# Separate semaphore for the last unit's probability sums in a fused attention and FFN kernel

A Trainium2 kernel in raw Bass, reviewed for correctness before it was run.

## The reference

~~~python
import numpy as np
import jax
import jax.numpy as jnp
def _softmax(x, axis=-1):
    return jax.nn.softmax(x, axis=axis)
def _gelu(x):
    return jax.nn.gelu(x, approximate=True)
def _silu(x):
    return jax.nn.silu(x)
def _sigmoid(x):
    return jax.nn.sigmoid(x)
def _layernorm(x, axis=-1, eps=1e-05):
    m = jnp.mean(x, axis=axis, keepdims=True)
    v = jnp.var(x, axis=axis, keepdims=True)
    return (x - m) / jnp.sqrt(v + eps)
def _scatter_add(tgt, idx, src, axis=0):
    return tgt.at[idx].add(src)
def _segment_sum(src, seg, n):
    return jax.ops.segment_sum(src, seg, n)
kernel_name = 'mk_prb_d1_jaxref_r8_756402'
def setup_inputs(seed: int=0):
    np.random.seed(seed)
    _w = jnp.asarray
    def _L0_attn_setup():
        import jax, jax.numpy as jnp
        import numpy as np
        HEADS = 16
        KV_HEADS = 8
        DIMS = 64
        IN_DIMS = 128
        B, S = (2, 256)
        def rope(x):
            seq_len, dim = (x.shape[-2], x.shape[-1])
            thetas = 1.0 / 1250 ** (jnp.arange(0, dim, 2) / dim)
            ang = jnp.arange(1, seq_len + 1)[:, None] * thetas[None, :]
            cos, sin = (jnp.cos(ang), jnp.sin(ang))
            xe, xo = (x[..., ::2], x[..., 1::2])
            real = xe * cos - xo * sin
            imag = xe * sin + xo * cos
            return jnp.stack([real, imag], axis=-1).reshape(x.shape)
        key = jax.random.key(seed)
        k1, k2, k3, k4, k5 = jax.random.split(key, 5)
        q = jax.random.normal(k1, (B, S, IN_DIMS), dtype=jnp.float32)
        sd = 1.0 / np.sqrt(IN_DIMS)
        Wq = jax.random.normal(k2, (IN_DIMS, HEADS * DIMS), dtype=jnp.float32) * sd
        Wk = jax.random.normal(k3, (IN_DIMS, KV_HEADS * DIMS), dtype=jnp.float32) * sd
        Wv = jax.random.normal(k4, (IN_DIMS, KV_HEADS * DIMS), dtype=jnp.float32) * sd
        Wo = jax.random.normal(k5, (HEADS * DIMS, IN_DIMS), dtype=jnp.float32) / np.sqrt(HEADS * DIMS)
        return {'q': q, 'Wq': Wq, 'Wk': Wk, 'Wv': Wv, 'Wo': Wo}
    _L0_attn_in = _L0_attn_setup()
    def _L0_ffn_setup():
        import jax, jax.numpy as jnp
        import numpy as np
        DIM = 128
        HIDDEN = 384
        SCALE = 1.0 / 127.0
        def _dequant(w_int, dtype):
            return w_int.astype(dtype) * jnp.asarray(SCALE, dtype)
        key = jax.random.key(seed)
        k_x, k_g, k_u, k_d = jax.random.split(key, 4)
        x = jax.random.normal(k_x, (4, 256, DIM), dtype=jnp.float32)
        w_gate = jax.random.randint(k_g, (HIDDEN, DIM), -127, 128, dtype=jnp.int32)
        w_up = jax.random.randint(k_u, (HIDDEN, DIM), -127, 128, dtype=jnp.int32)
        w_down = jax.random.randint(k_d, (DIM, HIDDEN), -127, 128, dtype=jnp.int32)
        return {'x': x, 'w_gate': w_gate, 'w_up': w_up, 'w_down': w_down}
    _L0_ffn_in = _L0_ffn_setup()
    _d = {'L0_attn_q': _L0_attn_in['q'], 'L0_attn_Wq': _L0_attn_in['Wq'], 'L0_attn_Wk': _L0_attn_in['Wk'], 'L0_attn_Wv': _L0_attn_in['Wv'], 'L0_attn_Wo': _L0_attn_in['Wo'], 'L0_ffn_w_gate': _L0_ffn_in['w_gate'], 'L0_ffn_w_up': _L0_ffn_in['w_up'], 'L0_ffn_w_down': _L0_ffn_in['w_down']}
    _x0 = _d['L0_attn_q']
    _d['L0_attn_q'] = jax.random.normal(jax.random.fold_in(jax.random.key(seed), 1), (4, 1024, 128), dtype=_x0.dtype)
    del _x0
    return _d
def reference(L0_attn_q, L0_attn_Wq, L0_attn_Wk, L0_attn_Wv, L0_attn_Wo, L0_ffn_w_gate, L0_ffn_w_up, L0_ffn_w_down):
    def _L0_attn_ref(q, Wq, Wk, Wv, Wo):
        import jax, jax.numpy as jnp
        import numpy as np
        HEADS = 16
        KV_HEADS = 8
        DIMS = 64
        IN_DIMS = 128
        B, S = (2, 256)
        def rope(x):
            seq_len, dim = (x.shape[-2], x.shape[-1])
            thetas = 1.0 / 1250 ** (jnp.arange(0, dim, 2) / dim)
            ang = jnp.arange(1, seq_len + 1)[:, None] * thetas[None, :]
            cos, sin = (jnp.cos(ang), jnp.sin(ang))
            xe, xo = (x[..., ::2], x[..., 1::2])
            real = xe * cos - xo * sin
            imag = xe * sin + xo * cos
            return jnp.stack([real, imag], axis=-1).reshape(x.shape)
        batch, seq_len, in_dims = q.shape
        kv = q
        xq = rope(q @ Wq)
        xk = rope(kv @ Wk)
        xv = kv @ Wv
        xk = jnp.repeat(xk, 2, axis=-1)
        xv = jnp.repeat(xv, 2, axis=-1)
        xq = xq.reshape(batch, seq_len, HEADS, DIMS).transpose(0, 2, 1, 3)
        xk = xk.reshape(batch, seq_len, HEADS, DIMS).transpose(0, 2, 3, 1)
        xv = xv.reshape(batch, seq_len, HEADS, DIMS).transpose(0, 2, 1, 3)
        scale = (DIMS / HEADS) ** (-0.5)
        scores = jax.nn.softmax(xq @ xk * scale, axis=-1)
        out = (scores @ xv).transpose(0, 2, 1, 3).reshape(batch, seq_len, -1)
        return out @ Wo
    def _L0_ffn_ref(x, w_gate, w_up, w_down):
        import jax, jax.numpy as jnp
        import numpy as np
        DIM = 128
        HIDDEN = 384
        SCALE = 1.0 / 127.0
        def _dequant(w_int, dtype):
            return w_int.astype(dtype) * jnp.asarray(SCALE, dtype)
        wg = _dequant(w_gate, x.dtype)
        wu = _dequant(w_up, x.dtype)
        wd = _dequant(w_down, x.dtype)
        gate = jnp.einsum('bsd,hd->bsh', x, wg)
        up = jnp.einsum('bsd,hd->bsh', x, wu)
        h = jax.nn.silu(gate) * up
        return jnp.einsum('bsh,dh->bsd', h, wd)
    x = L0_attn_q
    xn = _layernorm(x, axis=-1)
    x = x + _L0_attn_ref(xn, L0_attn_Wq, L0_attn_Wk, L0_attn_Wv, L0_attn_Wo) + _L0_ffn_ref(xn, L0_ffn_w_gate, L0_ffn_w_up, L0_ffn_w_down)
    return x
_drawn_inputs = setup_inputs
def setup_inputs(seed=0):
    import zlib
    import numpy as np
    out = dict(_drawn_inputs(seed))
    spreads = {}
    factors = {'L0_attn_Wq': 8.0, 'L0_attn_Wk': 8.0, 'L0_attn_Wv': 8.0, 'L0_attn_Wo': 8.0}
    for name, (base, spread) in spreads.items():
        noise = np.random.default_rng([zlib.crc32(name.encode()), seed]).standard_normal(out[name].shape)
        drawn = base * np.exp(spread * noise) if base else spread * noise
        out[name] = jnp.asarray(drawn.astype(out[name].dtype))
    for name, factor in factors.items():
        out[name] = (out[name] * factor).astype(out[name].dtype)
    return out
~~~

## The kernel before

This version failed with a semaphore race:

~~~text
SemaphoreRace: DVE (I-13953) increments semaphore 165:sum_done from 155 to 156 and is not ordered after Pool (I-14742)'s wait for it >= 154, which can be met by Pool (I-14739) (incremented it to 154) and also by this update: on hardware the wait may pass after either.
~~~

Parts that the change does not touch are left out, as marked.

~~~python
import numpy as np
import concourse.bass as bass
from concourse import mybir
from contextlib import ExitStack
B, S, D = 4, 1024, 128
HEADS, DIMS = 16, 64
E = DIMS // 2
HG = 4
G = HEADS // HG
STEPS = B * G
UNITS = 2 * STEPS
HALF = S // 2
KT = S // 128
QT = HALF // 128
HID = 384
HT = HID // 128
NT = B * S // 128
SPLIT_K = 3 * E
SCORE_K = SPLIT_K + 2
RING = 4
EPS = 1e-5
TILES = HG * QT
PACKS = 2 * (3 * HG + 1)
UNITS_B = UNITS // B
CHUNKS = B * S // HALF
FF = CHUNKS * HT
SCALE = float(np.float32(1.0 / 127.0))
GROUPS = [slice(0, KT), slice(KT, NT)]
TILES_AT = {n: 1 for n in range(5, 5 + TILES)}
PROJECT_AT = {12: 2, 18: 3}
TRANSPOSE_AT = {HT * c - 2: c for c in range(2, CHUNKS)}
NE = HG
INVERT_AFTER = 9
def build(nc, x, tables, w_qkv, wo_even, wo_odd, w_gu, w_down, ident_in, out):
    F32, F32R, I32 = mybir.dt.float32, mybir.dt.float32r, mybir.dt.int32
    ALU, ACT, AX = mybir.AluOpType, mybir.ActivationFunctionType, mybir.AxisListType
    NW = w_qkv.shape[2]
    NB = NW // 128
    xT_dram = nc.dram_tensor("xT_scratch", (128, 2, B * S), F32, kind="Internal").ap()
    w_dram = nc.dram_tensor("w_scratch", (128, G, 2, NW), F32, kind="Internal").ap()
    y_dram = nc.dram_tensor("y_scratch", (128, NT, D), F32, kind="Internal").ap()
    ctx = ExitStack()
    with ctx:
        def keep(name, shape, dt=F32, scope=ctx):
            return scope.enter_context(nc.sbuf_tensor(name, shape, dt))
        def sem(name):
            return ctx.enter_context(nc.semaphore(name))
# ... lines 48 to 61 left out
        o_raw = keep("o_raw", [128, HALF])
        den = keep("den", [128, HALF])
        den_inv = keep("den_inv", [128, QT, HG])
        y_part = keep("y_part", [128, HALF])
        o_norm = keep("o_norm", [128, HALF])
        y_acc = keep("y_acc", [128, KT, D])
        qk_pack = [None, None]
        with ExitStack() as early:
            w_raw = keep("w_raw", [128, G, NB, 128], F32, early)
            wgu_int = keep("wgu_int", [128, 2 * HT, 128], I32, early)
            wdn_int = keep("wdn_int", [128, HT, D], I32, early)
        qk_pack[0] = keep("qk_pack0", [128, 2, 2, HG, HALF], F32R)
        with ExitStack() as early:
            w_split = keep("w_split", [128, G, 2, NB, 128], F32R, early)
            hidden = keep("hidden", [128, HT, HALF], F32, early)
            silu = keep("silu", [128, 2, HALF], F32, early)
            stats = keep("stats", [128, NT, 6], F32, early)
            mean_var = keep("mean_var", [128, NT, 2], F32, early)
            rstd = keep("rstd", [128, 4, NT], F32, early)
        qk_pack[1] = keep("qk_pack1", [128, 2, 2, HG, HALF], F32R)
        with ExitStack() as early:
            xT_hl = keep("xT_hl", [128, 2, B * S], F32R, early)
        prob = keep("prob", [128, RING, HG, HALF])
        with ExitStack() as early:
            x_all = keep("x_all", [128, NT, D], F32, early)
        prob_sum = keep("prob_sum", [128, 2, HG, HALF])
        with ExitStack() as early:
            wgu = keep("wgu", [128, 2, 2 * HT, 128], F32R, early)
            wdn = keep("wdn", [128, HT, D], F32, early)
        prob_pair = keep("prob_pair", [128, HG, HALF])
        xn = [v_sb[min(c // 2, 1)][:, c % 2 * QT:(c % 2 + 1) * QT, :] for c in range(CHUNKS)]
        wgu_f = y_acc[:, 0:2 * HT, :]
        wo_e = o_norm[:].rearrange("p (g d) -> p g d", g=G)
        wo_o = den[:].rearrange("p (g d) -> p g d", g=G)
        y_ffn = [o_raw, y_part, o_norm, den]
        bank_o = ctx.enter_context(nc.psum_tensor("bank_o", [128, 512], F32))
        bank_m = ctx.enter_context(nc.psum_tensor("bank_m", [128, 512], F32))
        bank_s = ctx.enter_context(nc.psum_tensor("bank_s", [128, 2, 512], F32))
        scores = ctx.enter_context(nc.psum_tensor("scores", [128, 4, 512], F32))
        where = [bank_o, bank_s[:, 0, :]] + (CHUNKS - 2) * [scores[:, 2, :]]
        x0_in, x_in, w_in, ffn_in, wo_loaded = sem("x0_in"), sem("x_in"), sem("w_in"), sem("ffn_in"), sem("wo_loaded")
        x0_saved = sem("x0_saved")
        w_saved, xT_saved, wg_in, xb_in, table_in = (sem("w_saved"), sem("xT_saved"), sem("wg_in"),
            sem("xb_in"), sem("table_in"))
        y_saved, y_in = [sem(f"y_saved{n}") for n in range(4)], sem("y_in")
        head_packed, v_packed = [sem(f"head_packed{h}") for h in range(HG)], sem("v_packed")
        packed, max_packed, wo_in, out_done = sem("packed"), sem("max_packed"), sem("wo_in"), sem("out_done")
        stats_done, aggr_done, var_done, sqrt_done = sem("stats_done"), sem("aggr_done"), sem("var_done"), sem("sqrt_done")
        newton, xn_done, xT_ready, xT_hi, xT_lo = sem("newton"), sem("xn_done"), sem("xT_ready"), sem("xT_hi"), sem("xT_lo")
        w_hi, w_lo, filled, gu_f, gu_hi, gu_lo, wo_done = (sem("w_hi"), sem("w_lo"), sem("filled"), sem("gu_f"),
                                                          sem("gu_hi"), sem("gu_lo"), sem("wo_done"))
        gate_ready, up_ready, silu_done, hid_done = sem("gate_ready"), sem("up_ready"), sem("silu_done"), sem("hid_done")
        down_ready, down_read, yf_done, rstd_done = sem("down_ready"), sem("down_read"), sem("yf_done"), sem("rstd_done")
        proj_ready, rope_read, rope_done, hi_done, lo_done, v_staged = (sem("proj_ready"), sem("rope_read"),
            sem("rope_done"), sem("hi_done"), sem("lo_done"), sem("v_staged"))
        max_ready, max_read, max_hi, max_lo, maxT_ready, maxT_read = (sem("max_ready"), sem("max_read"),
            sem("max_hi"), sem("max_lo"), sem("maxT_ready"), sem("maxT_read"))
        score_ready, prob_ready, pv_done, pair_done, sum_done, den_ready = (sem("score_ready"),
            sem("prob_ready"), sem("pv_done"), sem("pair_done"), sem("sum_done"), sem("den_ready"))
        o_read, den_read, denT_ready, inv_done, inv_spread, inv_ready = (sem("o_read"), sem("den_read"),
            sem("denT_ready"), sem("inv_done"), sem("inv_spread"), sem("inv_ready"))
        o_done, y_ready, y_read, y_added = sem("o_done"), sem("y_ready"), sem("y_read"), sem("y_added")
        inv_block, o_block, y_block, out_block = sem("inv_block"), sem("o_block"), sem("y_block"), sem("out_block")
        block = ctx.enter_context(nc.Block())
        def at_least(eng, s, n):
            if isinstance(n, int) and n <= 0:
                return
            eng.wait_ge(s, n)
        LAST = UNITS - 1
        places = [bank_s[:, 0, :], bank_s[:, 1, :]] + [scores[:, c, :] for c in range(4)]
        y_last = scores[:, 0, :]
        def is_first(u):
            return isinstance(u, int) and u == 0
        def pairs_of_steps(body):
            for i in range(STEPS // 2):
                body(i, i == STEPS // 2 - 1)
        def is_second(u):
            return isinstance(u, int) and u <= 1
        def capped(n, most):
            return min(n, most) if isinstance(n, int) else n
        @block.sync
        def _(sp):
            sp.dma_start(x_all[:, 0:KT, :], x[0].rearrange("(n p) d -> p n d", p=128)).then_inc(x0_in, 16)
            sp.dma_start(ident[:], ident_in).then_inc(w_in, 16)
            sp.dma_start(w_raw[:].rearrange("p g c m -> p g (c m)"), w_qkv.rearrange("g p n -> p g n")).then_inc(w_in, 16)
            sp.dma_start(wgu_int[:], w_gu).then_inc(ffn_in, 16)
            sp.dma_start(wdn_int[:], w_down).then_inc(ffn_in, 16)
            sp.dma_start(table[:], tables[0]).then_inc(table_in, 16)
            for b in range(1, B):
                sp.dma_start(x_all[:, b * KT:(b + 1) * KT, :], x[b].rearrange("(n p) d -> p n d", p=128)).then_inc(x_in, 16)
            sp.dma_start(wo_e, wo_even).then_inc(wo_loaded, 16)
            sp.dma_start(wo_o, wo_odd).then_inc(wo_loaded, 16)
            def load_w(g):
                sp.dma_start(w_stage[:].bitcast(F32).rearrange("p a c m -> p a (c m)"),
                             w_dram[:, bass.ds(g, 1), :, :].rearrange("p g a n -> p (g a) n")).then_inc(wg_in, 16)
            def load_x(b):
                sp.dma_start(x_stage[:].bitcast(F32), xT_dram[:, :, bass.ds(b * S, S)]).then_inc(xb_in, 16)
            def load_tables(g):
                sp.dma_start(table[:].rearrange("p t c q -> p (t c q)"),
                             tables[bass.ds(g, 1)].rearrange("g p t c q -> p (g t c q)")).then_inc(table_in, 16)
            def pack_head(n, t, h, done):
                for r, parts in enumerate((slice(0, 3, 2), slice(0, 4, 3), slice(1, 3))):
                    sp.dma_start(qk_pack[n][r * E:(r + 1) * E, :, t, h, :].bitcast(F32),
                                 qk_stage[h * E:(h + 1) * E, parts, t, :].bitcast(F32)).then_inc(done, 16)
            def pack_heads(n, t):
                for h in range(HG):
                    pack_head(n, t, h, packed)
            def pack_v(n, t):
                sp.dma_start(v_sb[n][:, t * QT:(t + 1) * QT, :], v_stage[:, t * QT:(t + 1) * QT, :]).then_inc(packed, 16)
            def pack_max(v, n, t):
                sp.wait_ge(maxT_read, v + 1)
                sp.dma_start(qk_pack[n][SPLIT_K:SCORE_K, 0, t].bitcast(F32).rearrange("r h q -> r (h q)"),
                             max_rows[:]).then_inc(max_packed, 16)
            sp.wait_ge(lo_done, 4)
            sp.wait_ge(w_hi, G)
            sp.wait_ge(w_lo, G)
            sp.wait_ge(gu_f, 2)
            for h in range(HG):
                for t in range(2):
                    pack_head(0, t, h, head_packed[h])
            sp.wait_ge(rope_read, 8)
            load_tables(1)
            sp.wait_ge(v_staged, 2)
            sp.wait_ge(xT_ready, 2)
            for t in range(2):
                sp.dma_start(v_sb[0][:, t * QT:(t + 1) * QT, :], v_stage[:, t * QT:(t + 1) * QT, :]).then_inc(v_packed, 16)
            sp.dma_start(w_dram, w_split[:].rearrange("p g a c m -> p g a (c m)").bitcast(F32)).then_inc(w_saved, 16)
# ... lines 189 to 259 left out
        def _(pe):
# ... lines 261 to 290 left out
            def pv(u, kt, n):
# ... lines 292 to 294 left out
                for h in range(HG):
                    last = mm(bank_o[h * E:(h + 1) * E, :], v_sb[n][:, kt, h * E:(h + 1) * E], prob[:, kt % RING, h, :],
                              start=kt == 0, stop=kt == KT - 1)
                last.then_inc(pv_done, 1)
            def denominators(u, t):
                at_least(pe, y_read, u)
                pe.wait_ge(v_staged, capped(u + 5, UNITS))
                for h in range(HG):
                    mm(bank_m[h * E:(h + 1) * E, :], ones[:], prob[:, (KT - 1) % RING, h, :], start=True, stop=False)
                pe.wait_ge(sum_done, 5 * u + 5)
                for h in range(HG):
                    last = mm(bank_m[h * E:(h + 1) * E, :], ones[:], prob_sum[:, t, h, :], start=False, stop=True)
                last.then_inc(den_ready, 1)
            def transpose_den(u):
# ... lines 309 to 491 left out
                        pv_pair(kt)
                        score(kt, 1)
                        project_chunk(0)
                        score(kt, 2)
                        if do_max:
                            at_least(pe, o_done, u)
                            transpose_max(v)
                        project_chunk(1)
                        score(kt, 3)
                        project_chunk(2)
                    else:
                        project_chunk(3)
                        score(kt, 1)
                        if not last_pair:
                            pe.wait_ge(maxT_read, v + 1)
                            project_v(w, t, blocks=range(QT // 2))
                        score(kt, 2)
                        if not last_pair:
                            project_v(w, t, blocks=range(QT // 2, QT))
                        score(kt, 3)
            def body(i, last_pair):
                for j in range(2):
                    for t in range(2):
                        if 4 * i + 2 * j + t < LAST:
                            slot(i, j, t, last_pair)
            def last_score(k):
                if k < 2:
                    pe.wait_ge(prob_ready, NE * KT * LAST + k - 1)
                elif k < len(places):
                    pe.wait_ge(max_read, TILES * UNITS)
                else:
                    pe.wait_ge(prob_ready, NE * KT * LAST + k - len(places) + 1)
                kt, h = k // HG, k % HG
                mm(places[k % len(places)],
                   qk_pack[1][0:SCORE_K, 1, kt // QT, h, (kt % QT) * 128:(kt % QT + 1) * 128],
                   qk_pack[1][0:SCORE_K, 0, 1, h, :], start=True, stop=True).then_inc(score_ready, 1)
            def last_slot():
                pe.wait_ge(max_packed, 16 * LAST + 16)
                for kt in range(KT):
                    last_score(HG * kt)
                    last_score(HG * kt + 1)
                    if kt == 1:
                        pv(LAST - 1, KT - 2, 1)
                        pv(LAST - 1, KT - 1, 1)
                    elif kt % 2 == 1:
                        pv(LAST, kt - 3, 1)
                        pv(LAST, kt - 2, 1)
                    last_score(HG * kt + 2)
                    last_score(HG * kt + 3)
                    if kt == 1:
                        project_out(LAST - 2, 0, STEPS - 2)
                    elif kt == 2:
                        denominators(LAST - 1, 0)
                    elif kt == 3:
                        transpose_den(LAST - 1)
                    elif kt == 5:
                        transpose_inv(LAST - 1)
            def last_denominators():
                pe.wait_ge(y_read, LAST)
                for n, part in enumerate((prob[:, (KT - 2) % RING], prob_sum[:, 1], prob[:, (KT - 1) % RING])):
                    if n == 0:
                        pe.wait_ge(prob_ready, NE * (KT * LAST + KT - 1))
                    elif n == 1:
                        pe.wait_ge(sum_done, 5 * LAST + 5)
                    else:
                        pe.wait_ge(prob_ready, NE * KT * UNITS)
                    for h in range(HG):
                        last = mm(bank_m[h * E:(h + 1) * E, :], ones[:], part[:, h, :], start=n == 0, stop=n == 2)
                last.then_inc(den_ready, 1)
            def last_out(j):
                pe.wait_ge(o_block, j + 1)
                mm(y_last[:, j * D:(j + 1) * D], o_norm[:, j * 128:(j + 1) * 128], wo_stage[1][:],
                   start=True, stop=True).then_inc(y_block, 1)
            pairs_of_steps(body)
            last_slot()
            project_out(LAST - 1, 1, STEPS - 1)
            pv(LAST, KT - 2, 1)
            last_denominators()
            pv(LAST, KT - 1, 1)
            for j in range(QT):
                last_out(j)
        @block.scalar
        def _(act):
            A = nc.scalar.activation
            def stage_free(s):
                if isinstance(s, int) and s == 1:
                    for h in range(HG):
                        act.wait_ge(head_packed[h], 96)
                    act.wait_ge(v_packed, 32)
                else:
                    at_least(act, packed, 16 * PACKS * (s - 1))
            def round_hi(c, w, t, s):
                act.wait_ge(rope_done, 2 * w + c + 1)
                stage_free(s)
                nc.scalar.copy(qk_stage[:, 2 * c, t, :], rope[:, 2 * c, :]).then_inc(hi_done, 1)
            def stage_v(w, t, s):
                act.wait_ge(proj_ready, 5 * w + 5)
                stage_free(s)
                nc.scalar.copy(v_stage[:, t * QT:(t + 1) * QT, :].rearrange("p n d -> p (n d)"), bank_m[:]).then_inc(v_staged, 1)
            def read_maxT(v):
                act.wait_ge(maxT_ready, v + 1)
                at_least(act, max_packed, 16 * v)
                nc.scalar.copy(max_rows[:], bank_m[0:2 * TILES, 0:128]).then_inc(maxT_read, 1)
            def root(k):
                act.wait_ge(var_done, k + 1)
                A(rstd[:, 1, GROUPS[k]], rstd[:, 0, GROUPS[k]], ACT.Sqrt).then_inc(sqrt_done, 1)
            def round_w(g):
                nc.scalar.copy(w_split[:, g, 0], w_raw[:, g]).then_inc(w_hi, 1)
            def round_x(n):
                act.wait_ge(xT_ready, n + 1)
                nc.scalar.copy(xT_hl[:, 0, n * 512:(n + 1) * 512], where[n][:, :]).then_inc(xT_hi, 1)
            root(0)
            act.wait_ge(w_in, 32)
            round_w(0)
            for n in range(2):
                round_x(n)
            act.wait_ge(gu_f, 1)
            nc.scalar.copy(wgu[:, 0], wgu_f).then_inc(gu_hi, 1)
            for g in range(1, G):
                round_w(g)
            stage_v(0, 0, 0)
            for c in range(2):
                round_hi(c, 0, 0, 0)
            stage_v(1, 1, 0)
            root(1)
            gate_bank = [bank_o, bank_s[:, 0, :]]
            def read_down(c):
# ... lines 619 to 651 left out
                nc.scalar.copy(den[:], bank_m[:]).then_inc(den_read, 1)
            def spread_inv(u):
                act.wait_ge(inv_done, u + 1)
                nc.scalar.copy(den[:].rearrange("p (j h e) -> p j h e", j=QT, h=HG),
                               den_inv[:].unsqueeze(3).to_broadcast([128, QT, HG, E])).then_inc(inv_spread, 1)
            def read_y(u):
                act.wait_ge(y_ready, u + 1)
                at_least(act, y_added, u)
                nc.scalar.copy(y_part[:], bank_m[:]).then_inc(y_read, 1)
            def slot(i, j, t, last_pair):
                u, s = 4 * i + 2 * j + t, 2 * i + j
                first = is_first(u)
                staged = not (last_pair and (j, t) != (0, 0))
                for kt in range(KT):
                    if not (first and kt < RING):
                        act.wait_ge(pv_done, 8 * u + kt - 3)
                        if kt < 2:
                            act.wait_ge(pair_done, u)
                        elif kt == 2:
                            act.wait_ge(sum_done, 5 * u)
                        elif kt == 3:
                            act.wait_ge(den_ready, u)
                        elif kt < 6:
                            act.wait_ge(sum_done, 5 * u + 1)
                        else:
                            act.wait_ge(sum_done, 5 * u + kt - 4)
                    for h in range(HG):
                        act.wait_ge(score_ready, 32 * u + 4 * kt + h + 1)
                        A(prob[:, kt % RING, h, :], bank_s[:, h % 2, :], ACT.Exp).then_inc(prob_ready, 1)
                        if (kt, h) == (0, 2) and not first and staged:
                            stage_v(u + 3, 1 - t, s + 1 + t)
                        elif (kt, h) == (0, 3) and not first:
                            read_o(u - 1)
                        elif (kt, h) == (1, 1) and staged:
                            round_hi(0, u + 3, 1 - t, s + 1 + t)
                        elif (kt, h) == (1, 3) and not is_second(u):
                            read_y(u - 2)
                        elif (kt, h) == (2, 1):
                            if staged:
                                round_hi(1, u + 3, 1 - t, s + 1 + t)
                            if not first:
                                read_den(u - 1)
                        elif (kt, h) == (4, 1) and not first:
                            spread_inv(u - 1)
                        elif (kt, h) == (6, 2) and not (last_pair and j == 1 and t == 1):
                            read_maxT(u + 1)
            def body(i, last_pair):
                for j in range(2):
                    for t in range(2):
                        if 4 * i + 2 * j + t < LAST:
                            slot(i, j, t, last_pair)
            act.wait_ge(x0_saved, 16)
            act.wait_ge(xT_saved, 16 * (B - 1))
            def last_slot():
                for kt in range(KT):
                    act.wait_ge(pv_done, 8 * LAST + kt - 3)
                    if kt < 2:
                        act.wait_ge(pair_done, LAST)
                    elif kt == 2:
                        act.wait_ge(sum_done, 5 * LAST)
                    elif kt == 3:
                        act.wait_ge(den_ready, LAST)
                    elif kt < 6:
                        act.wait_ge(sum_done, 5 * LAST + 1)
                    else:
                        act.wait_ge(sum_done, 5 * LAST + kt - 4)
                    for h in range(HG):
                        k = HG * kt + h
                        act.wait_ge(score_ready, NE * KT * LAST + k + 1)
                        A(prob[:, kt % RING, h, :], places[k % len(places)], ACT.Exp).then_inc(prob_ready, 1)
                        if (kt, h) == (2, 0):
                            read_o(LAST - 1)
                        elif (kt, h) == (2, 2):
                            read_y(LAST - 2)
                        elif (kt, h) == (3, 2):
                            read_den(LAST - 1)
                        elif (kt, h) == (4, 3):
                            spread_inv(LAST - 1)
            pairs_of_steps(body)
            last_slot()
            read_y(LAST - 1)
            read_o(LAST)
        @block.vector
        def _(dve):
            V = nc.vector
            def rotate(w, t, s):
                at_least(dve, lo_done, 2 * w)
                dve.wait_ge(table_in, 16 * (s + 1))
                for k in range(2):
                    dve.wait_ge(proj_ready, 5 * w + 2 * k + 1)
                    V.tensor_tensor(scores[:, 2 * k, :], scores[:, 2 * k, :], table[:, t, 2 * k, :], ALU.mult).then_inc(rope_read, 1)
                    dve.wait_ge(proj_ready, 5 * w + 2 * k + 2)
                    V.tensor_tensor(rope[:, 2 * k + 1, :], scores[:, 2 * k + 1, :], table[:, t, 2 * k + 1, :], ALU.mult).then_inc(rope_read, 1)
                    dve.wait_ge(rope_read, 4 * w + 2 * k + 2)
                    V.tensor_tensor(rope[:, 2 * k, :], scores[:, 2 * k, :], rope[:, 2 * k + 1, :], ALU.add).then_inc(rope_done, 1)
            def reduce_tile(v, m, places=2):
                dve.wait_ge(max_ready, TILES * v + m + 1)
                at = 2 * (m % places)
                V.tensor_reduce(row_max[:, m:m + 1], scores[:, at:at + 2, :].rearrange("p c k -> p (c k)"),
                                axis=AX.X, op=ALU.max).then_inc(max_read, 1)
            def split_max(v):
                dve.wait_ge(max_read, TILES * v + TILES)
                at_least(dve, maxT_ready, v)
                V.tensor_copy(max_hl[:, 0, :].bitcast(F32R), row_max[:]).then_inc(max_hi, 1)
                dve.wait_ge(max_hi, v + 1)
                V.tensor_tensor(max_hl[:, 1, :], row_max[:], max_hl[:, 0, :], ALU.subtract).then_inc(max_lo, 1)
            V.memset(ones[:], 1.0).then_inc(filled, 1)
            def statistics(k):
                tiles = GROUPS[k]
                for n in range(tiles.start, tiles.stop):
                    V.bn_stats(stats[:, n, :], x_all[:, n, :]).then_inc(stats_done, 1)
                for n in range(tiles.start, tiles.stop):
                    dve.wait_ge(stats_done, n + 1)
                    V.bn_aggr(mean_var[:, n, :], stats[:, n, :]).then_inc(aggr_done, 1)
                dve.wait_ge(aggr_done, tiles.stop)
                V.tensor_scalar(rstd[:, 0, tiles], mean_var[:, tiles, 1], EPS, None, ALU.add).then_inc(var_done, 1)
                dve.wait_ge(sqrt_done, k + 1)
                V.reciprocal(rstd[:, 2, tiles], rstd[:, 1, tiles]).then_inc(newton, 1)
                dve.wait_ge(newton, 4 * k + 1)
                V.tensor_tensor(rstd[:, 3, tiles], rstd[:, 2, tiles], rstd[:, 2, tiles], ALU.mult).then_inc(newton, 1)
                dve.wait_ge(newton, 4 * k + 2)
                V.tensor_tensor(rstd[:, 1, tiles], rstd[:, 3, tiles], rstd[:, 0, tiles], ALU.mult).then_inc(newton, 1)
                dve.wait_ge(newton, 4 * k + 3)
                V.tensor_scalar(rstd[:, 3, tiles], rstd[:, 1, tiles], -0.5, 1.5, ALU.mult, ALU.add).then_inc(newton, 1)
                dve.wait_ge(newton, 4 * k + 4)
                V.tensor_tensor(rstd[:, 1, tiles], rstd[:, 2, tiles], rstd[:, 3, tiles], ALU.mult).then_inc(rstd_done, 1)
            def normalise_x(c):
                dve.wait_ge(rstd_done, min(c // 2, 1) + 1)
                if c >= 4:
# ... lines 781 to 800 left out
            V.tensor_scalar(wgu_f, wgu_int[:], SCALE, None, ALU.mult).then_inc(gu_f, 1)
            V.tensor_scalar(wdn[:], wdn_int[:], SCALE, None, ALU.mult).then_inc(gu_f, 1)
            dve.wait_ge(gu_hi, 1)
            V.tensor_tensor(wgu[:, 1], wgu_f, wgu[:, 0].bitcast(F32), ALU.subtract).then_inc(gu_lo, 1)
            rotate(0, 0, 0)
            dve.wait_ge(x_in, 16 * (B - 1))
            statistics(1)
            up_bank = [bank_m, bank_s[:, 1, :]]
            tile = 0
            for n in range(FF):
                dve.wait_ge(silu_done, n + 1)
                dve.wait_ge(up_ready, n + 1)
                at_least(dve, down_ready, n + 1 - HT)
                V.tensor_tensor(hidden[:, n % HT, :], silu[:, n % 2, :], up_bank[n % 2][:, :], ALU.mult).then_inc(hid_done, 1)
                if n == 1:
                    rotate(1, 1, 0)
                for _ in range(TILES_AT.get(n, 0)):
                    reduce_tile(0, tile, 1)
                    tile += 1
                    if tile == TILES:
                        split_max(0)
                if n in PROJECT_AT:
                    rotate(PROJECT_AT[n], PROJECT_AT[n] % 2, PROJECT_AT[n] // 2)
                if n + 1 in TRANSPOSE_AT:
                    normalise_x(TRANSPOSE_AT[n + 1])
                if n in TRANSPOSE_AT:
                    low_x(TRANSPOSE_AT[n])
            def pair_sum(u):
                dve.wait_ge(prob_ready, NE * (KT * u + 6))
                at_least(dve, sum_done, 5 * u - 1)
                V.tensor_tensor(prob_pair[:], prob[:, 4 % RING], prob[:, 5 % RING], ALU.add).then_inc(pair_done, 1)
            def invert(u):
                dve.wait_ge(denT_ready, u + 1)
                V.reciprocal(den_inv[:], bank_m[:].rearrange("p (j h e) -> p j h e", j=QT, h=HG)[:, :, :, 0]).then_inc(inv_done, 1)
            def normalise(u):
                dve.wait_ge(inv_ready, u + 1)
                dve.wait_ge(o_read, u + 1)
                at_least(dve, y_ready, u)
                V.tensor_tensor(o_norm[:], o_raw[:], bank_m[:], ALU.mult).then_inc(o_done, 1)
            def slot(i, j, t, last_pair):
                u = 4 * i + 2 * j + t
                do_max = not (last_pair and j == 1 and t == 1)
                if do_max:
                    for m in range(TILES):
                        reduce_tile(u + 1, m)
                        if m == INVERT_AFTER and not is_first(u):
                            invert(u - 1)
                    split_max(u + 1)
                else:
                    invert(u - 1)
                if not is_first(u):
                    normalise(u - 1)
                pair_sum(u)
                if not last_pair:
                    rotate(u + 4, t, 2 * i + j + 2)
            def body(i, last_pair):
                for j in range(2):
                    for t in range(2):
                        if 4 * i + 2 * j + t < LAST:
                            slot(i, j, t, last_pair)
            def last_sum(n, kt):
                dve.wait_ge(prob_ready, NE * (KT * LAST + kt + 1))
                if n == 0:
                    V.tensor_tensor(prob_sum[:, 1], prob[:, 0], prob[:, 1], ALU.add).then_inc(sum_done, 1)
                else:
                    dve.wait_ge(sum_done, 5 * LAST + n)
                    V.tensor_tensor(prob_sum[:, 1], prob_sum[:, 1], prob[:, kt % RING], ALU.add).then_inc(sum_done, 1)
            def last_slot():
                dve.wait_ge(den_ready, LAST - 1)
                for n, kt in enumerate(range(1, KT - 2)):
                    last_sum(n, kt)
                    if kt == 3:
                        invert(LAST - 1)
                    elif kt == KT - 3:
                        normalise(LAST - 1)
            def last_block(j):
                cols = slice(j * 128, (j + 1) * 128)
                if j == 0:
                    dve.wait_ge(den_ready, UNITS)
                V.reciprocal(den[:, cols], bank_m[:, cols]).then_inc(inv_block, 1)
                dve.wait_ge(inv_block, j + 1)
                if j == 0:
                    dve.wait_ge(o_read, UNITS)
                    dve.wait_ge(y_ready, LAST)
                V.tensor_tensor(o_norm[:, cols], o_raw[:, cols], den[:, cols], ALU.mult).then_inc(o_block, 1)
            def last_add(j):
                dve.wait_ge(y_block, j + 1)
                y = y_acc[:, QT + j, :]
                V.tensor_tensor(y, y_last[:, j * D:(j + 1) * D], y, ALU.add).then_inc(out_block, 1)
            pairs_of_steps(body)
            last_slot()
            dve.wait_ge(y_added, LAST - 1)
            for j in range(QT):
                last_block(j)
                if j > 0:
                    last_add(j - 1)
            last_add(QT - 1)
        @block.gpsimd
        def _(pool):
            TT = nc.gpsimd.tensor_tensor
            def split_lo(w, t):
                for k in range(2):
                    pool.wait_ge(hi_done, 2 * w + k + 1)
                    TT(qk_stage[:, 2 * k + 1, t, :], rope[:, 2 * k, :], qk_stage[:, 2 * k, t, :].bitcast(F32), ALU.subtract).then_inc(lo_done, 1)
            for g in range(1, G):
                pool.wait_ge(w_hi, g + 1)
                pool.wait_ge(w_lo, g)
                TT(w_split[:, g, 1], w_raw[:, g], w_split[:, g, 0].bitcast(F32), ALU.subtract).then_inc(w_lo, 1)
            split_lo(0, 0)
            pool.wait_ge(wo_loaded, 32)
            TT(wo_sum[:], wo_e, wo_o, ALU.add).then_inc(wo_done, 1)
            split_lo(1, 1)
            pool.wait_ge(w_hi, G)
            pool.wait_ge(w_lo, G)
            pool.wait_ge(gu_f, 2)
            pool.wait_ge(lo_done, 4)
            nc.gpsimd.memset(qk_pack[0][SPLIT_K:SCORE_K, 1].bitcast(F32), -1.0).then_inc(filled, 1)
            pool.wait_ge(filled, 2)
            def add_x(c):
                pool.wait_ge(down_read, c + 1)
                to = y_acc[:, c * QT:(c + 1) * QT, :].rearrange("p n d -> p (n d)") if c < 2 else y_ffn[c % 4][:]
                done = TT(to, to, x_all[:, c * QT:(c + 1) * QT, :].rearrange("p n d -> p (n d)"), ALU.add)
                if c < 2:
                    done.then_inc(y_in, 8)
                else:
                    done.then_inc(yf_done, 1)
            for c in range(CHUNKS):
                if c == 4:
                    split_lo(2, 0)
                add_x(c)
# ... lines 931 to 936 left out
            def add_probs(u, t):
                at_least(pool, den_ready, u - 1)
                pool.wait_ge(prob_ready, NE * (KT * u + 2))
                TT(prob_sum[:, t], prob[:, 0], prob[:, 1], ALU.add).then_inc(sum_done, 1)
                for n, kt in enumerate((2, 3, 4, 6)):
                    if kt == 4:
                        pool.wait_ge(pair_done, u + 1)
                    else:
                        pool.wait_ge(prob_ready, NE * (KT * u + kt + 1))
                    pool.wait_ge(sum_done, 5 * u + n + 1)
                    part = prob_pair[:] if kt == 4 else prob[:, kt % RING]
                    TT(prob_sum[:, t], prob_sum[:, t], part, ALU.add).then_inc(sum_done, 1)
            def add_out(u, t, b):
                pool.wait_ge(y_read, u + 1)
                pool.wait_ge(y_in, 16 * b + 16)
                at_least(pool, y_added, u)
                y = y_acc[:, t * QT:(t + 1) * QT, :].rearrange("p n d -> p (n d)")
                TT(y, y_part[:], y, ALU.add).then_inc(y_added, 1)
            def slot(i, j, t, last_pair):
                u = 4 * i + 2 * j + t
# ... lines 957 to 969 left out
_INPUTS = ["x", "tables", "w_qkv", "wo_even", "wo_odd", "w_gu", "w_down", "ident_in"]
# ... lines 971 to 987 left out
def kernel(**inputs):
# ... lines 989 to 1009 left out
    args = [nc.dram_tensor(n, arrays[n].shape, mybir.dt.from_np(arrays[n].dtype), kind="ExternalInput").ap() for n in _INPUTS]
    out = nc.dram_tensor("out", (B, S, D), mybir.dt.float32, kind="ExternalOutput").ap()
# ... lines 1012 to 1015 left out
~~~

## The change

The kernel fuses layernorm, 16-head attention and a gated FFN, and runs attention as 32 pipelined units. Pool adds up the softmax denominators for units 0 to 30, and the Vector engine does it for the last unit so that the tail is shorter. The change gives the Vector engine's five additions their own semaphore, `tail_sum`, so that `sum_done` is incremented by Pool alone. The Tensor and Scalar engine waits that concern the last unit's sums move to the new semaphore with counts starting from zero.

~~~diff
--- before.py
+++ after.py
@@ -121,8 +121,9 @@
         o_read, den_read, denT_ready, inv_done, inv_spread, inv_ready = (sem("o_read"), sem("den_read"),
             sem("denT_ready"), sem("inv_done"), sem("inv_spread"), sem("inv_ready"))
         o_done, y_ready, y_read, y_added = sem("o_done"), sem("y_ready"), sem("y_read"), sem("y_added")
         inv_block, o_block, y_block, out_block = sem("inv_block"), sem("o_block"), sem("y_block"), sem("out_block")
+        tail_sum = sem("tail_sum")
         block = ctx.enter_context(nc.Block())
         def at_least(eng, s, n):
             if isinstance(n, int) and n <= 0:
                 return
@@ -551,9 +552,9 @@
                 for n, part in enumerate((prob[:, (KT - 2) % RING], prob_sum[:, 1], prob[:, (KT - 1) % RING])):
                     if n == 0:
                         pe.wait_ge(prob_ready, NE * (KT * LAST + KT - 1))
                     elif n == 1:
-                        pe.wait_ge(sum_done, 5 * LAST + 5)
+                        pe.wait_ge(tail_sum, 5)
                     else:
                         pe.wait_ge(prob_ready, NE * KT * UNITS)
                     for h in range(HG):
                         last = mm(bank_m[h * E:(h + 1) * E, :], ones[:], part[:, h, :], start=n == 0, stop=n == 2)
@@ -711,11 +712,11 @@
                         act.wait_ge(sum_done, 5 * LAST)
                     elif kt == 3:
                         act.wait_ge(den_ready, LAST)
                     elif kt < 6:
-                        act.wait_ge(sum_done, 5 * LAST + 1)
+                        act.wait_ge(tail_sum, 1)
                     else:
-                        act.wait_ge(sum_done, 5 * LAST + kt - 4)
+                        act.wait_ge(tail_sum, kt - 4)
                     for h in range(HG):
                         k = HG * kt + h
                         act.wait_ge(score_ready, NE * KT * LAST + k + 1)
                         A(prob[:, kt % RING, h, :], places[k % len(places)], ACT.Exp).then_inc(prob_ready, 1)
@@ -860,12 +861,12 @@
                             slot(i, j, t, last_pair)
             def last_sum(n, kt):
                 dve.wait_ge(prob_ready, NE * (KT * LAST + kt + 1))
                 if n == 0:
-                    V.tensor_tensor(prob_sum[:, 1], prob[:, 0], prob[:, 1], ALU.add).then_inc(sum_done, 1)
+                    V.tensor_tensor(prob_sum[:, 1], prob[:, 0], prob[:, 1], ALU.add).then_inc(tail_sum, 1)
                 else:
-                    dve.wait_ge(sum_done, 5 * LAST + n)
-                    V.tensor_tensor(prob_sum[:, 1], prob_sum[:, 1], prob[:, kt % RING], ALU.add).then_inc(sum_done, 1)
+                    dve.wait_ge(tail_sum, n)
+                    V.tensor_tensor(prob_sum[:, 1], prob_sum[:, 1], prob[:, kt % RING], ALU.add).then_inc(tail_sum, 1)
             def last_slot():
                 dve.wait_ge(den_ready, LAST - 1)
                 for n, kt in enumerate(range(1, KT - 2)):
                     last_sum(n, kt)
~~~

## The check

The check is the build for the chip, then a run in the instruction-level simulator with its race detector on. The run must end, and the outputs must be finite and agree with the reference within bounds. The ways it can end:

A. it passes
B. a data race: two accesses to the same memory (SBUF, PSUM or DRAM) that nothing orders, a PSUM bank conflict among them
C. a semaphore race: a wait that different increments can meet, or an increment or clear that is not ordered with a wait and can change what the wait sees
D. deadlock or hang: instructions wait on each other for ever, whether the build finds the cycle, the simulator stops, or the run times out
E. NaN or inf turns up in an output or on the way
F. wrong values: finite, but they differ from the reference by more than the check allows
G. a read of memory that was never written or still holds another tile's data, or an access out of bounds
H. the build refuses the kernel: no space, an operand or instruction that the hardware rules do not allow, or a check of the builder such as low-precision accumulation
I. the chip stops the program with an error

## The review, before the run

Constants: `LAST` = 31, `KT` = 8, `RING` = 4, `UNITS` = 32.

**The reported race.** Pool increments `sum_done` five times per unit for units 0–30, ending at 155. `last_sum` now increments only `tail_sum`, so Pool's wait for 154 can be met only by Pool. Visible waits on `sum_done` stop at 155: `denominators(LAST - 1, 0)` and ACT's `kt == 2`. None is left waiting for 156 or more.

**`tail_sum` counts.** `enumerate(range(1, KT - 2))` gives kt 1..5, so five increments, all on DVE. DVE waits for 1..4, ACT for 1, 1, 2, 3, and PE for 5. All are reachable.

**Ring reuse in the last unit.**
- ACT kt 4 and 5 overwrite slots 0 and 1, read by sum n=0 (`tail_sum` 1).
- kt 6 overwrites slot 2, read by n=1 (2). kt 7 overwrites slot 3, read by n=2 (3).
- `pv_done` 249..252 covers the PV reads.

**Ordering lost by the split.** The old waits also implied that Pool had finished unit 30. ACT still waits for `sum_done` 155 at kt 2, and PE waits for it in `denominators(30, 0)`. DVE's first write to `prob_sum[:, 1]` follows `den_ready` 30, so unit 29's Pool writes and PE reads are finished. Safe.

**Deadlock.** Score k ≥ 6 needs exp k−6. `denominators(30)` needs `y_read` 30, which ACT gives after exp 10, and score 10 is issued earlier. `transpose_den` needs `read_den(30)` after exp 14, and score 14 is issued earlier. `transpose_inv` needs `spread_inv` after exp 19, also already fed. No cycle found.

**Tail SBUF buffers.**
- `den` is free after `inv_ready` 31.
- `o_norm` is free after `y_ready` 31.
- `o_raw` is covered by `o_read` 32.
- The upper half of `y_acc` is covered by `y_added` 30, and Pool's last add writes the lower half.

**Denominator.** `prob_sum` holds kt 0–5, and kt 6 and 7 are added by matmul. The four heads start groups in separate quadrants of `bank_m`. Numerics are otherwise unchanged.

**Least trusted place: the output blocks.** The earlier run stopped at the first `last_sum`, so that run did not vouch for the code after it. `y_last = scores[:, 0, :]` is [128, 512] fp32, exactly one PSUM bank, and all four output blocks go into it.

- PE `last_out(j)` waits only for `pe.wait_ge(o_block, j + 1)`.
- DVE runs `last_block(0)`, `last_block(1)`, `last_add(0)`, `last_block(2)`, `last_add(1)`, and so on.
- `o_block` reaches 2 when `last_block(1)` ends. That releases PE's `last_out(1)`, which writes columns 128–255.
- DVE then goes to `last_add(0)`, which waits for `y_block` 1 and reads columns 0–127 of the same bank on all 128 partitions.

Nothing orders `last_out(1)` against `last_add(0)`. The same holds for `last_out(2)` with `last_add(1)` and `last_out(3)` with `last_add(2)`. `last_out(2)` is ordered after `last_add(0)`, but that does not help the adjacent pairs.

The columns are disjoint, so a byte-level check would accept this. The Trainium skill's PSUM page says a TensorE write and a VectorE access to one bank and quadrant collide even at disjoint columns. In the other PSUM handoffs that are visible, the whole bank is handed over before another engine uses it. One bank per block, for example `scores[:, j, 0:D]`, or a wait for the preceding add before `last_out(j)`, would close this.

The remaining doubt is whether this tail already passed in an earlier version, and whether the detector works at bank granularity. Hidden SP and Pool code could also hold a stale `sum_done` wait, but the visible counts make that unlikely.

Chances: A 0.40, B 0.48, C 0.04, D 0.03, E 0.01, F 0.02, G 0.01, H 0.01, I 0.00.

Forecast: B

## The result

The version failed with a data race.

~~~text
PsumBankConflict: PSUM bank conflict (core 0): PE WRITE(scores) and the earlier DVE READ(scores) both use PSUM bank 4, partitions 0-31, and nothing orders them: the earlier instruction is DVE instruction #1016 and engine PE is only synchronized with DVE instructions through #1015. Two engines may not access one 2048-byte PSUM bank within the same 32-partition quadrant at the same time, reads included and whether or not their bytes overlap (here partitions 0-127 on DVE and 0-127 on PE): the bank is one single-ported RAM per partition and the hardware does not arbitrate. On trn2 the NEFF runs to completion and NRT reports TRAINIUM_NC_ERROR_TYPE_PSUM_COLLISION (NRT_EXEC_COMPLETED_WITH_ERR, code 1004), a colliding read can return corrupted data and a colliding Activation or DVE write is mostly dropped; measured for every pairing of a PE write, an Activation read or write and a DVE read or write in one block, clean across quadrants and across banks. Order the two with a semaphore wait, or put them on different banks. (neuron-cc's scheduler fences such pairs, in a pass concourse does not run; Tile serializes the accesses to each PSUM bank.)
Prior Instruction I-13983 : DVE TensorTensor wait:S[y_block]>=1 out=[dt.float32@y_acc_set+512:[[1024, 128], [1, 128]]] in=[dt.float32@scores_set:[[2048, 128], [1, 128]], dt.float32@y_acc_set+512:[[1024, 128], [1, 128]]] op=AluOpType.add  update:S[out_block]++1
Current Instruction I-8339 :  PE Matmult wait:S[o_block]>=2 out=[dt.float32@scores_set+128:[[2048, 128], [1, 128]]] in=[dt.float32@wo_stage1_set:[[128, 128], [1, 128]], dt.float32@o_norm_set+128:[[512, 128], [1, 128]]] start_tensor_calc=True stop_tensor_calc=True tile_size=(128, 128) tile_position=(0, 0)  update:S[y_block]++1
~~~

## The repair

A later version passed the same check. Against the failing version:

~~~diff
--- before.py
+++ after.py
@@ -124,19 +124,19 @@
         inv_block, o_block, y_block, out_block = sem("inv_block"), sem("o_block"), sem("y_block"), sem("out_block")
         tail_sum = sem("tail_sum")
         block = ctx.enter_context(nc.Block())
         def at_least(eng, s, n):
             if isinstance(n, int) and n <= 0:
                 return
             eng.wait_ge(s, n)
         LAST = UNITS - 1
         places = [bank_s[:, 0, :], bank_s[:, 1, :]] + [scores[:, c, :] for c in range(4)]
-        y_last = scores[:, 0, :]
+        y_last = [scores[:, c, 0:D] for c in range(QT)]
         def is_first(u):
             return isinstance(u, int) and u == 0
         def pairs_of_steps(body):
             for i in range(STEPS // 2):
                 body(i, i == STEPS // 2 - 1)
         def is_second(u):
             return isinstance(u, int) and u <= 1
         def capped(n, most):
             return min(n, most) if isinstance(n, int) else n
@@ -555,19 +555,19 @@
                     elif n == 1:
                         pe.wait_ge(tail_sum, 5)
                     else:
                         pe.wait_ge(prob_ready, NE * KT * UNITS)
                     for h in range(HG):
                         last = mm(bank_m[h * E:(h + 1) * E, :], ones[:], part[:, h, :], start=n == 0, stop=n == 2)
                 last.then_inc(den_ready, 1)
             def last_out(j):
                 pe.wait_ge(o_block, j + 1)
-                mm(y_last[:, j * D:(j + 1) * D], o_norm[:, j * 128:(j + 1) * 128], wo_stage[1][:],
+                mm(y_last[j], o_norm[:, j * 128:(j + 1) * 128], wo_stage[1][:],
                    start=True, stop=True).then_inc(y_block, 1)
             pairs_of_steps(body)
             last_slot()
             project_out(LAST - 1, 1, STEPS - 1)
             pv(LAST, KT - 2, 1)
             last_denominators()
             pv(LAST, KT - 1, 1)
             for j in range(QT):
                 last_out(j)
@@ -881,19 +881,19 @@
                 V.reciprocal(den[:, cols], bank_m[:, cols]).then_inc(inv_block, 1)
                 dve.wait_ge(inv_block, j + 1)
                 if j == 0:
                     dve.wait_ge(o_read, UNITS)
                     dve.wait_ge(y_ready, LAST)
                 V.tensor_tensor(o_norm[:, cols], o_raw[:, cols], den[:, cols], ALU.mult).then_inc(o_block, 1)
             def last_add(j):
                 dve.wait_ge(y_block, j + 1)
                 y = y_acc[:, QT + j, :]
-                V.tensor_tensor(y, y_last[:, j * D:(j + 1) * D], y, ALU.add).then_inc(out_block, 1)
+                V.tensor_tensor(y, y_last[j], y, ALU.add).then_inc(out_block, 1)
             pairs_of_steps(body)
             last_slot()
             dve.wait_ge(y_added, LAST - 1)
             for j in range(QT):
                 last_block(j)
                 if j > 0:
                     last_add(j - 1)
             last_add(QT - 1)
         @block.gpsimd
~~~

## Which parts matter

Each of these was run through the same check:

- only the part of the repair at lines 564 to 564 (from `mm(y_last[:, j * D:(j + 1) * D], o_norm[:, j * 128:(j + 1) * 128], wo_`) of the failing version: was refused by the build ("AssertionError: matmul output partition dimension mismatch: expected 128 (lhsT free dimension), but got 512 /   line 1013, in kernel: build(nc, *args, out) /   line 260, in build: @block.tensor")
- only the part of the repair at lines 890 to 890 (from `V.tensor_tensor(y, y_last[:, j * D:(j + 1) * D], y, ALU.add).then_inc(`) of the failing version: was refused by the build ("AssertionError: tensor_tensor partition size mismatch: AP[0] has 128 partitions, AP[1] has 512 partitions /   line 1013, in kernel: build(nc, *args, out) /   line 735, in build: @block.vector")
- the repair without its part at lines 133 to 133 (from `y_last = scores[:, 0, :]`) of the failing version: was refused by the build ("AssertionError: matmul output partition dimension mismatch: expected 128 (lhsT free dimension), but got 512 /   line 1013, in kernel: build(nc, *args, out) /   line 260, in build: @block.tensor")

## Why

The fault lies in how the four output blocks of the last unit use PSUM. `y_last = scores[:, 0, :]` is one row of 512 fp32 values, exactly one 2048-byte bank. `last_out(j)` writes columns `j * D:(j + 1) * D` of it on PE, and `last_add(j)` reads the same columns on DVE.

The printed PSUM tensors put `bank_o` in bank 0, `bank_m` in bank 1, `bank_s` in banks 2 and 3, and `scores` in banks 4 to 7. All four blocks therefore share bank 4, the bank in the message.

The closing loops on DVE give this order: `last_block(0)`, `last_block(1)`, `last_add(0)`, `last_block(2)`, `last_add(1)`, `last_block(3)`, `last_add(2)`, `last_add(3)`. PE runs `last_out(0)` to `last_out(3)`, each behind `pe.wait_ge(o_block, j + 1)` alone.

The multiply in `last_block(1)` raises `o_block` to 2, and that releases `last_out(1)`. The next DVE instruction is the add of `last_add(0)`. Its wait, `dve.wait_ge(y_block, j + 1)` with j = 0, orders it after `last_out(0)` but says nothing about `last_out(1)`. PE may thus write columns 128 to 255 of bank 4 while DVE reads columns 0 to 127 of it.

The message names this pair:
- The DVE add waits for `S[y_block]>=1` and writes at `y_acc_set+512`. Since QT × D = 512, this is j = 0.
- The PE matmul waits for `S[o_block]>=2` and writes at `scores_set+128`, so j = 1.
- PE is synchronized with DVE only through #1015, and the read is #1016, one instruction later.

By the same count `last_out(2)` is unordered with `last_add(1)`, and `last_out(3)` with `last_add(2)`. The report shows only the first pair.

The repair sets `y_last = [scores[:, c, 0:D] for c in range(QT)]`, so the blocks land in banks 4, 5, 6 and 7. Each bank then has one PE write and one DVE read, ordered by `y_block`. The banks are free by then, because `last_denominators` on PE waits for `prob_ready` at `NE * KT * UNITS`, after every Exp has read its scores. The repair removes the sharing, so it cures the conflict rather than silencing the check.

The new definition moves the data. The other two edits, `mm(y_last[j], ...)` and `V.tensor_tensor(y, y_last[j], y, ALU.add)`, only adapt the accesses to the list. The runs show that either access edit alone, and both together without the definition, are refused by the build: `y_last[j]` of the old view picks a partition instead of a bank. The definition without both access edits was not run. By the code, slicing a Python list with `[:, ...]` cannot work, so the three belong together.

The `tail_sum` lines have no part in this fault, and the repair leaves them alone. `y_last`, `last_out` and `last_add` read the same in the version before, whose only printed error concerns the first `last_sum` (`sum_done` 155 to 156), ahead of the output blocks. That the conflict was already there follows from the code; no run shows it.

A second remedy, making `last_out(j)` wait on `out_block` for the preceding add, would order each pair but serialize the blocks. It was not run.

## On a chip

It could do harm: the Trainium skill's page on PSUM reports that a TensorE write overlapping a VectorE read in one bank and quadrant raises a collision error even at disjoint columns, with the run ending in status 1004 and the reader mostly getting wrong data. Here such a read feeds `y_acc` and so the output. No chip run is shown, so whether the two instructions would in fact overlap in time is open.

## The review in hindsight

The review was right in letter and in place. The deciding step was writing out the DVE order of `last_block` and `last_add`, and noting that `o_block` 2 releases `last_out(1)` just before `last_add(0)` reads the same bank. It then applied the rule by bank and quadrant instead of by column, and listed all three adjacent pairs. The tool reported the first of them.

It also noticed that the earlier run stopped at the first `last_sum` and so vouched for nothing after it. Of the two remedies it named, the first, one bank per block through `scores[:, j, 0:D]`, is the one that passed; the wait was not run.

The 0.40 left on a pass rested partly on the thought that the tail might have passed in some earlier version, for which nothing was shown. The other doubt, whether the detector works by bank, could not be settled from the code, but the list of endings under The check names a PSUM bank conflict in B.

## What to carry to other kernels

When a result is split into column blocks so that PE can write one while another engine reads the last, count the bytes: accesses by two engines to one 2048-byte bank in the same 32-partition quadrant conflict when nothing orders them, even though their columns are disjoint. Write out each engine's order and check that the write of block j + 1 waits for the read of block j to complete; if not, a wait is needed, or a separate bank per block that no earlier use still holds. When a fix removes an error that stopped a run early, review the code after that point as if it had never been run.
